# A change to a kernel

A Trainium2 kernel in raw Bass. Each change is traced through the code before it is run; then its result is given, and at the end why.

## The inputs

From the reference program:

~~~python
kernel_name = 'mk_seq_preln_d1_jaxref_r4_7795d9'
~~~

The reference program's inputs, by name, type and shape:

~~~text
L0_attn_x: float32 [16, 512, 256]
L0_attn_mask: int32 [2, 512]
L0_attn_Wq: float32 [256, 256]
L0_attn_Wk: float32 [256, 256]
L0_attn_Wv: float32 [256, 256]
L0_attn_gq: float32 [16]
L0_attn_bq: float32 [16]
L0_attn_gk: float32 [16]
L0_attn_bk: float32 [16]
L0_attn_Wo: float32 [256, 256]
L0_attn_bo: float32 [256]
L0_ffn_w_ln1: float32 [256]
L0_ffn_Wq: float32 [256, 1024]
L0_ffn_Wkva: float32 [256, 64]
L0_ffn_Wkvb: float32 [32, 512]
L0_ffn_Wo: float32 [1024, 256]
L0_ffn_w_ln2: float32 [256]
L0_ffn_Wgate: float32 [256, 8]
L0_ffn_expert_bias: float32 [8]
L0_ffn_Wg: float32 [8, 256, 128]
L0_ffn_Wu: float32 [8, 256, 128]
L0_ffn_Wd: float32 [8, 128, 256]
L0_ffn_sWg: float32 [1, 256, 128]
L0_ffn_sWu: float32 [1, 256, 128]
L0_ffn_sWd: float32 [1, 128, 256]
~~~

## The kernel

This version passes the check below. Parts that the changes do not touch are left out, as marked.

~~~python
from contextlib import ExitStack
import numpy as np
import concourse.bass as bass
from concourse import mybir
F32 = mybir.dt.float32
F32R = mybir.dt.float32r
BF16 = mybir.dt.bfloat16
ALU = mybir.AluOpType
ACT = mybir.ActivationFunctionType
AX = mybir.AxisListType
P = 128
NB, L, C = 16, 512, 256
NT = L // P
KC = C // P
H = 16
D = C // H
HP = 32
G = 4
NG = H // G
M = 1
NM = G // M
SPLITS = 6
SD = SPLITS * D
R = 32
DK = 2 * R
E, I = 8, 128
NE = E + 1
EPS = 1e-5
UNITS = NG * NT
BLOCKS = NG * NT * (NT + 1) // 2
ACT_COPIES = (False,) * 7 + (True,) * 3
ACT_COPIES_LAST = (False,) * 7 + (True, False, True)
def acts(n):
    group = len(ACT_COPIES)
    return (ACT_COPIES if n < BLOCKS - group else ACT_COPIES_LAST)[n % group]
def act_count(n):
    return sum(acts(i) for i in range(n))
ACT_BLOCKS = act_count(BLOCKS)
DVE_BLOCKS = BLOCKS - ACT_BLOCKS
ORDER = (0, 1, 2, 3)
def tile_of(u):
    return ORDER[u % NT]
def first_block(u):
    return u // NT * NT * (NT + 1) // 2 + sum(j + 1 for j in ORDER[:u % NT])
class Signal:
    def __init__(self, sem, per_batch, before=0):
        self.sem, self.per_batch, self.before = sem, per_batch, before
    def at(self, b, n):
        return b * self.per_batch + (self.before + n)
def build(nc, t):
    ctx = ExitStack()
    with ctx:
        _build(nc, ctx, t)
def _build(nc, ctx, dram):
    base = (nc.sbuf_base + 63) // 64 * 64
    place = [base]
    def at(name, shape, dt, offset):
        return nc.alloc_sbuf_tensor_at(name, shape, dt, offset=offset)
    def size(shape, dt):
        n = 2 if dt == BF16 else 4
        for s in shape[1:]:
            n *= s
        return (n + 63) // 64 * 64
    def new(name, shape, dt):
        x = at(name, shape, dt, place[0])
        place[0] += size(shape, dt)
        return x
    wqkv = new("wqkv", [P, 2, KC, 3 * C], F32R)
    woa = new("woa", [P, 2, NG, C], F32R)
    wq2 = new("wq2", [P, 2, KC, H * DK], F32R)
    wkv = new("wkv", [P, 2, KC, 3 * R], F32R)
    wob = new("wob", [P, 2, NG, C], F32R)
# ... lines 73 to 79 left out
    sinq = new("sinq", [P, NT, R], F32)
    coskt = new("coskt", [P, L], F32)
    gam = new("gam", [P, 2, D], F32)
    bet = new("bet", [P, 2, D], F32)
# ... lines 84 to 134 left out
    stk = at("stk", [P, 2, 2 * H, SPLITS, D], BF16, o + 12288)
    kf = at("kf", [P, L], F32, o)
    ka = at("ka", [P, L], F32, o + 2048)
    kb = at("kb", [P, L], F32, o + 4096)
    qf = at("qf", [P, 2, 8, DK], F32, o + 8192)
    ta = at("ta", [P, 2, 8, R], F32, o + 12288)
    tb = at("tb", [P, 2, 8, R], F32, o + 14336)
    stq = at("stq", [P, 2, 8, 2, DK], F32R, o + 16384)
    va = new("va", [P, NT, H, HP], F32)
    khh = new("khh", [P, L], F32R)
    kll = new("kll", [P, L], F32R)
    vb = new("vb", [P, NT, R], F32)
    osb = new("osb", [P, L], F32)
# ... lines 148 to 156 left out
    r_wob = new("r_wob", [R, H, C], F32)
    r_wq2 = new("r_wq2", [P, KC, H, DK], F32)
    r_kva = new("r_kva", [P, KC, 3 * R], F32)
    r_wobf = new("r_wobf", [P, NG, C], F32)
# ... lines 161 to 166 left out
    scores = ctx.enter_context(nc.psum_tensor("scores", [P, 4, 512], F32))
    bank = [scores[:, i] for i in range(4)]
    bank += [ctx.enter_context(nc.psum_tensor(f"bank{i}", [P, 512], F32))[:, :] for i in range(4, 8)]
    def sem(name):
        return ctx.enter_context(nc.semaphore(name))
# ... lines 172 to 202 left out
    kv_psum = Signal(sem("kv_psum"), 1)
    kv_copied = Signal(sem("kv_copied"), 1)
    kf_ready = Signal(sem("kf_ready"), 1)
    khh_ready = Signal(sem("khh_ready"), 1)
    kll_ready = Signal(sem("kll_ready"), 1)
    vb_psum = Signal(sem("vb_psum"), 1)
    vb_ready = Signal(sem("vb_ready"), 1)
    q_psum = Signal(sem("q_psum"), 2 * NT)
    nope_ready = Signal(sem("nope_ready"), 2 * NT)
    rot_ready = Signal(sem("rot_ready"), 2 * NT)
    rope_ready = Signal(sem("rope_ready"), 2 * NT)
    qh_ready = Signal(sem("qh_ready"), 2 * NT)
    ql_ready = Signal(sem("ql_ready"), 2 * NT)
    qt_psum = Signal(sem("qt_psum"), 4 * NT)
    qt_act = Signal(sem("qt_act"), 2 * NT)
    qt_dve = Signal(sem("qt_dve"), 2 * NT)
    s_psum = Signal(sem("s_psum"), 2 * NM * UNITS)
    negmax_ready = Signal(sem("negmax_ready"), 2 * NM * UNITS)
    prob_ready = Signal(sem("prob_ready"), 2 * G * UNITS)
    probt_psum = Signal(sem("probt_psum"), 2 * BLOCKS)
    probt_act = Signal(sem("probt_act"), 2 * ACT_BLOCKS)
    probt_dve = Signal(sem("probt_dve"), 2 * DVE_BLOCKS)
    pv_done = Signal(sem("pv_done"), 2 * UNITS)
    rsum_ready = Signal(sem("rsum_ready"), 2 * NG)
    rexp_ready = Signal(sem("rexp_ready"), 2 * NG)
    rsumt_psum = Signal(sem("rsumt_psum"), 2 * NG)
    osb_ready = Signal(sem("osb_ready"), 2 * NG)
    onm_ready = Signal(sem("onm_ready"), 2 * NG)
    oth_ready = Signal(sem("oth_ready"), 2 * NG)
    otl_ready = Signal(sem("otl_ready"), 2 * NG)
    y_psum = Signal(sem("y_psum"), 2 * NT)
    y_added = Signal(sem("y_added"), 2 * NT)
    gatet_psum = Signal(sem("gatet_psum"), 1)
    gatet_copied = Signal(sem("gatet_copied"), 1)
    gate_psum = Signal(sem("gate_psum"), 1)
    logits_ready = Signal(sem("logits_ready"), 1)
    pexp_ready = Signal(sem("pexp_ready"), 1)
    gate_up_psum = Signal(sem("gate_up_psum"), NE)
    silu_ready = Signal(sem("silu_ready"), NE)
    hid_ready = Signal(sem("hid_ready"), NE)
    hidh_ready = Signal(sem("hidh_ready"), NE)
    hidl_ready = Signal(sem("hidl_ready"), NE)
    down_psum = Signal(sem("down_psum"), 2 * NE)
    down_added = Signal(sem("down_added"), NE, before=1)
    dve_passed, pe_passed, pool_passed = sem("dve_passed"), sem("pe_passed"), sem("pool_passed")
    dve_link = sem("dve_link")
    pool_link = sem("pool_link")
    act_link = sem("act_link")
    DVE_LINKS, POOL_LINKS, ACT_LINKS = 31, 16, 4
    block = ctx.enter_context(nc.Block())
    def settle(eng, passed):
        eng.sem_inc(passed, 1)
    class Chain:
        def __init__(self, eng, semaphore, per_batch):
            self.eng, self.sem, self.per_batch = eng, semaphore, per_batch
            self.b, self.n, self.before = 0, 0, None
        def start(self, b):
            if self.before is None:
                self.before = self.n
            self.b, self.n = b, 0
        def link(self, ins):
            self.n += 1
            ins.then_inc(self.sem, 1)
            self.eng.wait_ge(self.sem, self.b * self.per_batch + ((self.before or 0) + self.n))
        def end(self, last):
            assert self.n == self.per_batch - (self.before if last else 0), (self.n, self.per_batch)
    def block_copied(b, a, n):
        if acts(n):
            return probt_act.sem, probt_act.at(b, a * ACT_BLOCKS + act_count(n + 1))
        return probt_dve.sem, probt_dve.at(b, a * DVE_BLOCKS + n + 1 - act_count(n + 1))
    XT = (xth, xtl)
    KV_STEP = 2
    TOKEN_BANK = (2, 4, 4)
    TERMS = ((0, 0), (0, 1), (1, 0))
    SPLIT = ((r_woa, woa, 0), (r_d, wd, 0), (r_qkv, wqkv, 1), (r_wq2, wq2, 2), (r_kva, wkv, 3), (r_wobf, wob, 4),
             (r_gu, wgu, 5), (r_gate, wgate, 6))
    def flat(x):
        s = [f"d{i}" for i in range(len(x.shape) - 1)]
        return x.rearrange(f"p {' '.join(s)} -> p ({' '.join(s)})")
    n_raw = [0]
    @block.sync
    def _(sp):
        def load(dst, src):
            sp.dma_start(dst, src).then_inc(raw_loaded, 16)
            n_raw[0] += 16
        for n, name in enumerate(("wq1t", "wk1t", "wv1t")):
            load(r_qkv[:, :, n * C:(n + 1) * C], dram[name].rearrange("(k p) n -> p k n", p=P))
        load(r_wqt[:, :, :], dram["wq2_nope_t"].rearrange("h j c -> j h c"))
        load(r_kvbt[:, :, :], dram["wkvb_t"].rearrange("h j r -> j h r"))
        for k in range(KC):
            load(r_wqr[:, k], dram["wq2"][k * P:(k + 1) * P].rearrange("p (h d) -> p h d", h=H)[:, :, R:DK])
        load(r_kva[:, :, 0:DK], dram["wkva"].rearrange("(k p) n -> p k n", p=P))
        load(r_wob[:, :, :], dram["wo2"].rearrange("(h d) n -> d h n", h=H)[0:R])
        for name, n in (("w_ln1", 0), ("w_ln2", 1)):
            for k in range(KC):
                load(r_ln[:, n, k:k + 1], dram[name][k * P:(k + 1) * P].rearrange("(p o) -> p o", o=1))
        for n, name in enumerate(("g", "u")):
            for k in range(KC):
                rows = slice(k * P, (k + 1) * P)
                load(r_gu[:, 0, k, n * I:(n + 1) * I], dram["sw" + name][0, rows])
                load(r_gu[:, 1:NE, k, n * I:(n + 1) * I], dram["w" + name][:, rows].rearrange("e p i -> p e i"))
        load(r_d[:, 0], dram["swd"][0])
        load(r_d[:, 1:NE], dram["wd"].rearrange("e i c -> i e c"))
        load(r_gate[:, :, :], dram["wgate"].rearrange("(k p) e -> p k e", p=P))
        load(ident[:, :], dram["ident"])
        load(ident16[:, :], dram["ident16"])
        load(mask16[:, :], dram["mask16"])
        load(below[:, :, :], dram["below"].rearrange("(o e) f -> o e f", o=1).to_broadcast([P, E, E]))
        load(cosq[:, :, :], dram["cos"].rearrange("(t p) r -> p t r", p=P))
        load(sinq[:, :, :], dram["sin"].rearrange("(t p) r -> p t r", p=P))
        load(coskt[R:2 * R], dram["cos_t"])
        load(coskt[2 * R:3 * R], dram["sin_t"])
        for n, (g_, b_) in enumerate((("gq", "bq"), ("gk", "bk"))):
            load(gam[:, n], dram[g_].rearrange("(o d) -> o d", o=1).to_broadcast([P, D]))
# ... lines 317 to 333 left out
        sp.wait_ge(out_stored.sem, 16 * (NB + 1))
    @block.gpsimd
    def _(pool):
        chain = Chain(pool, pool_link, POOL_LINKS)
        nc.gpsimd.memset(r_woa[:, :, :], 0.0).then_inc(zeroed, 1)
        nc.gpsimd.memset(expo[:, :], -0.5)
        pool.wait_ge(weights_ready, len(SPLIT))
        nc.gpsimd.memset(va[:, :, :, :], 0.0).then_inc(va_zeroed, 1)
        pool.wait_ge(va_zeroed, 1)
        def root(b, stage, n, count):
            pool.wait_ge(var_ready.sem, var_ready.at(b, count))
            nc.gpsimd.tensor_tensor(rstd[:, stage, n], var[:, stage, n], expo[:, :], ALU.pow).then_inc(rstd_ready.sem, 1)
        def spread_sums(b, a):
            for g in range(NG):
                pool.wait_ge(rsum_ready.sem, rsum_ready.at(b, a * NG + g + 1))
                if g > 0:
                    pool.wait_ge(rsumt_psum.sem, rsumt_psum.at(b, a * NG + g))
                settle(pool, pool_passed)
                nc.gpsimd.tensor_copy(rexp[:, :, :, :], rsum[:, a, g * NT:(g + 1) * NT].unsqueeze(3).to_broadcast([P, NT, G, HP])).then_inc(rexp_ready.sem, 1)
                if g == NG - 1:
                    break
                pool.wait_ge(oth_ready.sem, oth_ready.at(b, a * NG + g + 1))
                nc.gpsimd.tensor_tensor(otl[:, g], onm[:, :], oth[:, g].bitcast(F32), ALU.subtract).then_inc(otl_ready.sem, 1)
        root(0, 0, 0, 1)
        def sequence(b, last):
            chain.start(b)
            pool.wait_ge(xn_ready.sem, xn_ready.at(b, NT))
            for t in range(NT):
                nc.gpsimd.tensor_tensor(x_in[:, t], x_in[:, t], bo[:, :], ALU.add).then_inc(xb_ready.sem, 1)
            for t in range(NT):
                s = t % 2
                pool.wait_ge(root_ready.sem, root_ready.at(b, t + 1))
                y, y2, w = rq[:, s, 0], rq[:, s, 1], rq[:, s, 2]
                chain.link(nc.gpsimd.tensor_tensor(y2, y, y, ALU.mult))
                chain.link(nc.gpsimd.tensor_tensor(w, y2, ssq[:, s], ALU.mult))
                settle(pool, pool_passed)
                chain.link(nc.gpsimd.tensor_scalar(y2, w, -0.5, 1.5, ALU.mult, ALU.add))
                if t >= 2:
                    pool.wait_ge(qn_ready.sem, qn_ready.at(b, t - 1))
                nc.gpsimd.tensor_tensor(rq[:, s, 3], y, y2, ALU.mult).then_inc(rq_ready.sem, 1)
                pool.wait_ge(qn_ready.sem, qn_ready.at(b, t + 1))
                v = qn[:, s].rearrange("p (w h d) -> p w h d", w=2, h=H)
                chain.link(nc.gpsimd.tensor_tensor(v, v, gam[:, :, :].unsqueeze(2).to_broadcast([P, 2, H, D]), ALU.mult))
                nc.gpsimd.tensor_tensor(v, v, bet[:, :, :].unsqueeze(2).to_broadcast([P, 2, H, D]), ALU.add).then_inc(qhat_ready.sem, 1)
            spread_sums(b, 0)
            root(b, 1, 1, 2)
            root(b, 1, 0, 3)
            for n in range(2 * NT):
                pool.wait_ge(rot_ready.sem, rot_ready.at(b, n + 1))
                if n >= 2:
                    pool.wait_ge(ql_ready.sem, ql_ready.at(b, n - 1))
                nc.gpsimd.tensor_tensor(qf[:, n % 2, :, R:DK], ta[:, n % 2], tb[:, n % 2], ALU.add).then_inc(rope_ready.sem, 1)
            spread_sums(b, 1)
            root(b, 2, 0, 4)
            if not last:
                root(b + 1, 0, 0, 1)
            chain.end(last)
        with pool.Fori(0, NB - 1) as b:
            sequence(b, last=False)
        sequence(NB - 1, last=True)
    @block.tensor
    def _(pe):
        mm = nc.tensor.matmul
        pe.wait_ge(raw_loaded, n_raw[0])
        for k in range(KC):
            for h in range(H):
                last = mm(bank[k][:, h * R:(h + 1) * R], r_wqt[:, h, k * P:(k + 1) * P], r_kvbt[:, h], start=True, stop=True)
        for g in range(NG):
            for q in range(G):
                h = g * G + q
                last = mm(bank[2 + g // 2][q * R:(q + 1) * R, (g % 2) * C:(g % 2 + 1) * C], r_kvbt[:, h], r_wob[:, h], start=True, stop=True)
        last.then_inc(folded_psum, 1)
        pe.wait_ge(weights_ready, len(SPLIT))
        pe.wait_ge(va_zeroed, 1)
        def transpose_tokens(b, stage):
            for t in range(NT):
                pe.wait_ge(xn_ready.sem, xn_ready.at(b, stage * NT + t + 1))
                for k in range(KC):
                    ins = nc.tensor.transpose(bank[TOKEN_BANK[stage] + k][:, t * P:(t + 1) * P], xn[:, t, k * P:(k + 1) * P], ident[:, :])
                    if t == NT - 1:
                        ins.then_inc(xt_psum.sem, 1)
        def hi_split(b, stage):
            pe.wait_ge(xth_ready.sem, xth_ready.at(b, (stage + 1) * KC))
        def lo_split(b, stage):
            pe.wait_ge(xtl_ready.sem, xtl_ready.at(b, (stage + 1) * KC))
        def project_qkv(b, t):
            for out, cols, done in ((bank[t][:, :], slice(0, 2 * C), qk_psum),
                                    (bank[4 + t][:, 0:C], slice(2 * C, 3 * C), v_psum)):
                if done is v_psum and t == 0:
                    pe.wait_ge(down_added.sem, down_added.at(b, 0))
                for m, (x_, w_) in enumerate(TERMS):
                    if t == 0 and m == 2:
                        lo_split(b, 0)
                    for k in range(KC):
                        ins = mm(out, XT[x_][:, k, t * P:(t + 1) * P], wqkv[:, w_, k, cols],
                                 start=m == 0 and k == 0, stop=m == 2 and k == KC - 1)
                ins.then_inc(done.sem, 1)
# ... lines 431 to 444 left out
        def score(b, a, u, part):
            g, j = u // NT, tile_of(u)
            n = (j + 1) * P
            for q in range(M * part, M * part + M):
# ... lines 449 to 453 left out
                else:
                    m = max(n, 2 * P)
                    tok = qt[:, h, j * P:(j + 1) * P]
                    mm(bank[q][:, 0:m], tok, khh[:, 0:m], start=True, stop=False)
                    mm(bank[q][:, 0:m], tok, kll[:, 0:m], start=False, stop=False)
                ins = mm(bank[q][:, n - P:n], ident16[:, :], mask16[:, :], start=False, stop=True)
            ins.then_inc(s_psum.sem, 1)
        def transpose_prob(b, a, u):
            j = tile_of(u)
            pe.wait_ge(prob_ready.sem, prob_ready.at(b, (a * UNITS + u + 1) * G))
            for i in range(j + 1):
                n = first_block(u) + i
                if n >= 2:
                    pe.wait_ge(*block_copied(b, a, n - 2))
                for q in range(G):
                    ins = nc.tensor.transpose(bank[4 + n % 2][:, q * P:(q + 1) * P], prob[:, u % 2, q, i * P:(i + 1) * P], ident[:, :])
                ins.then_inc(probt_psum.sem, 1)
        def weigh_values(b, a, u):
            g, j = u // NT, tile_of(u)
            if u % NT == 0 and g > 0:
                pe.wait_ge(osb_ready.sem, osb_ready.at(b, a * NG + g))
            for i in range(j + 1):
                pe.wait_ge(*block_copied(b, a, first_block(u) + i))
                for q in range(G):
                    val = va[:, i, g * G + q] if a == 0 else vb[:, i]
                    ins = mm(bank[6][q * HP:(q + 1) * HP, j * P:(j + 1) * P], val, probt[:, u % 2, i, q * P:(q + 1) * P],
                             start=i == 0, stop=i == j)
            ins.then_inc(pv_done.sem, 1)
        def transpose_sums(b, a, g):
            pe.wait_ge(rexp_ready.sem, rexp_ready.at(b, a * NG + g + 1))
            if g > 0:
                pe.wait_ge(onm_ready.sem, onm_ready.at(b, a * NG + g))
            for j in range(NT):
                ins = nc.tensor.transpose(bank[7][:, ORDER[j] * P:(ORDER[j] + 1) * P], rexp[:, j].rearrange("p q r -> p (q r)"), ident[:, :])
            ins.then_inc(rsumt_psum.sem, 1)
# ... lines 489 to 506 left out
        def project_out(b, a, g):
            w = (woa, wob)[a]
            pe.wait_ge(oth_ready.sem, oth_ready.at(b, a * NG + g + 1))
            pe.wait_ge(otl_ready.sem, otl_ready.at(b, a * NG + g + 1))
            for t in range(NT):
                for m, (x_, w_) in enumerate(TERMS):
                    ins = mm(bank[t][:, 0:C], (oth, otl)[x_][:, g, t * P:(t + 1) * P], w[:, w_, g],
                             start=m == 0 and g == 0, stop=m == 2 and g == NG - 1)
                if g == NG - 1:
                    ins.then_inc(y_psum.sem, 1)
        def project_kv(b):
            for m, (x_, w_) in enumerate(TERMS):
                for k in range(KC):
                    ins = mm(bank[6][0:3 * R, :], wkv[:, w_, k], XT[x_][:, k], start=m == 0 and k == 0, stop=m == 2 and k == KC - 1)
            ins.then_inc(kv_psum.sem, 1)
        def project_q(b, n):
            t, w = divmod(n, 2)
            if n >= 4:
                pe.wait_ge(nope_ready.sem, nope_ready.at(b, n - 3))
                pe.wait_ge(rot_ready.sem, rot_ready.at(b, n - 3))
            for m, (x_, w_) in enumerate(TERMS):
                if n == 0 and m == 2:
                    lo_split(b, 1)
                for k in range(KC):
                    ins = mm(bank[n % 4][:, :], XT[x_][:, k, t * P:(t + 1) * P], wq2[:, w_, k, w * 512:(w + 1) * 512],
                             start=m == 0 and k == 0, stop=m == 2 and k == KC - 1)
            ins.then_inc(q_psum.sem, 1)
        def transpose_q(b, n):
            pe.wait_ge(qh_ready.sem, qh_ready.at(b, n + 1))
            pe.wait_ge(ql_ready.sem, ql_ready.at(b, n + 1))
            for r in range(2):
                m = 2 * n + r
                if m >= 3:
                    copied = qt_dve if (m - 3) % 2 else qt_act
                    pe.wait_ge(copied.sem, copied.at(b, (m - 3) // 2 + 1))
                for i in range(4):
                    ins = nc.tensor.transpose(bank[(4, 5, 7)[m % 3]][:, i * P:(i + 1) * P],
                                              stq[:, n % 2, 4 * r + i].rearrange("p s d -> p (s d)").bitcast(F32), ident[:, :])
                ins.then_inc(qt_psum.sem, 1)
        def gate_up(b, e):
            s = e % 2
            if e == 1:
                pe.wait_ge(logits_ready.sem, logits_ready.at(b, 1))
            if e >= 2:
                pe.wait_ge(hid_ready.sem, hid_ready.at(b, e - 1))
            for w in range(2):
                for m, (x_, w_) in enumerate(TERMS):
                    for k in range(KC):
                        ins = mm(bank[2 * s + w][:, :], wgu[:, w_, e, k, w * I:(w + 1) * I], XT[x_][:, k],
                                 start=m == 0 and k == 0, stop=m == 2 and k == KC - 1)
            ins.then_inc(gate_up_psum.sem, 1)
        def down(b, e):
            s = e % 2
            pe.wait_ge(hidh_ready.sem, hidh_ready.at(b, e + 1))
            pe.wait_ge(hidl_ready.sem, hidl_ready.at(b, e + 1))
            if e >= 2:
                pe.wait_ge(down_added.sem, down_added.at(b, e - 1))
            for t in range(NT):
                for m, (x_, w_) in enumerate(TERMS):
                    ins = mm(bank[4 + 2 * s + t // 2][:, (t % 2) * C:(t % 2 + 1) * C], (hidh, hidl)[x_][:, s, t * P:(t + 1) * P],
                             wd[:, w_, e], start=m == 0, stop=m == 2)
                if t % 2:
                    ins.then_inc(down_psum.sem, 1)
        def sequence(b, last):
            hi_split(b, 0)
            for t in range(NT):
                project_qkv(b, t)
            for t in range(NT):
                transpose_stack(b, t)
            pe.wait_ge(stackt_act.sem, stackt_act.at(b, 2 * NT))
            pe.wait_ge(stackt_dve.sem, stackt_dve.at(b, 2 * NT))
            attend(b, 0)
            transpose_tokens(b, 1)
            hi_split(b, 1)
            for n in range(2 * NT):
                project_q(b, n)
                if n == KV_STEP:
                    project_kv(b)
                if n > 1:
                    transpose_q(b, n - 2)
                if n == KV_STEP + 3:
                    pe.wait_ge(kf_ready.sem, kf_ready.at(b, 1))
                    settle(pe, pe_passed)
                    for t in range(NT):
                        ins = nc.tensor.transpose(bank[6][:, t * R:(t + 1) * R], kf[0:R, t * P:(t + 1) * P], ident[0:R, 0:R])
                    ins.then_inc(vb_psum.sem, 1)
            transpose_q(b, 2 * NT - 2)
            transpose_q(b, 2 * NT - 1)
            pe.wait_ge(qt_act.sem, qt_act.at(b, 2 * NT))
            pe.wait_ge(qt_dve.sem, qt_dve.at(b, 2 * NT))
            pe.wait_ge(kll_ready.sem, kll_ready.at(b, 1))
            pe.wait_ge(vb_ready.sem, vb_ready.at(b, 1))
            attend(b, 1)
            transpose_tokens(b, 2)
            hi_split(b, 2)
            for m, (x_, w_) in enumerate(TERMS):
                if m == 2:
                    lo_split(b, 2)
                for k in range(KC):
                    ins = mm(bank[3][0:E, :], wgate[:, w_, k], XT[x_][:, k], start=m == 0 and k == 0, stop=m == 2 and k == KC - 1)
            ins.then_inc(gatet_psum.sem, 1)
            pe.wait_ge(gatet_copied.sem, gatet_copied.at(b, 1))
            settle(pe, pe_passed)
            for t in range(NT):
                ins = nc.tensor.transpose(bank[2][:, t * E:(t + 1) * E], lgt[0:E, t * P:(t + 1) * P], ident[0:E, 0:E])
            ins.then_inc(gate_psum.sem, 1)
            gate_up(b, 0)
            for e in range(NE):
                if e + 1 < NE:
                    gate_up(b, e + 1)
                elif not last:
                    transpose_tokens(b + 1, 0)
                down(b, e)
        transpose_tokens(0, 0)
        with pe.Fori(0, NB - 1) as b:
            sequence(b, last=False)
        sequence(NB - 1, last=True)
    @block.scalar
    def _(act):
        chain = Chain(act, act_link, ACT_LINKS)
        def copy(out, in_, **k):
            return nc.scalar.activation(out, in_, ACT.Copy, **k)
        act.wait_ge(raw_loaded, n_raw[0])
        for raw, w, gains in SPLIT:
            if gains:
                act.wait_ge(scaled, gains)
            copy(w[:, 0], raw[tuple([slice(None)] * len(raw.shape))]).then_inc(hi_ready, 1)
        act.preload_act_table_set("natural_log_exp_and_others")
        def split_tokens(b, stage):
            for k in range(KC):
                act.wait_ge(xt_psum.sem, xt_psum.at(b, stage * KC + k + 1))
                copy(xth[:, k], bank[TOKEN_BANK[stage] + k][:, :]).then_inc(xth_ready.sem, 1)
        def copy_stack(b, t):
            for quad in (0, 2):
                act.wait_ge(stackt_psum.sem, stackt_psum.at(b, 4 * t + quad + 1))
                copy(qkt[:, quad * 8:(quad + 1) * 8, t * P:(t + 1) * P],
                     bank[4 + quad].bitcast(BF16)[0:SD].rearrange("p (h t) -> p h t", h=8)).then_inc(stackt_act.sem, 1)
        def exps(b, a, u, part):
            j = tile_of(u)
            n = (j + 1) * P
            act.wait_ge(negmax_ready.sem, negmax_ready.at(b, (a * UNITS + u) * NM + part + 1))
            if u >= 2:
                act.wait_ge(probt_psum.sem, probt_psum.at(b, a * BLOCKS + first_block(u - 1)))
            for q in range(M * part, M * part + M):
                nc.scalar.activation(prob[:, u % 2, q, 0:n], bank[q][:, 0:n], ACT.Exp, bias=negmax[:, a, u, q:q + 1],
                                     accum_out=sums[:, a, u, q:q + 1]).then_inc(prob_ready.sem, 1)
        def copy_block(b, a, u, i):
            n = first_block(u) + i
            act.wait_ge(probt_psum.sem, probt_psum.at(b, a * BLOCKS + n + 1))
            if u >= 2:
                act.wait_ge(pv_done.sem, pv_done.at(b, a * UNITS + u - 1))
            copy(probt[:, u % 2, i], bank[4 + n % 2][:, :]).then_inc(probt_act.sem, 1)
        def copy_out(b, a, g):
            act.wait_ge(pv_done.sem, pv_done.at(b, a * UNITS + (g + 1) * NT))
            if g > 0:
                act.wait_ge(onm_ready.sem, onm_ready.at(b, a * NG + g))
            copy(osb[:, :], bank[6][:, :]).then_inc(osb_ready.sem, 1)
        def split_out(b, a, g):
            act.wait_ge(onm_ready.sem, onm_ready.at(b, a * NG + g + 1))
            copy(oth[:, g], onm[:, :]).then_inc(oth_ready.sem, 1)
        def attend(b, a):
            for u in range(UNITS + 1):
# ... lines 669 to 685 left out
        def sequence(b, last):
            chain.start(b)
            for step in range(NT + 3):
                t = step - 1
                if 0 <= t < NT:
                    s = t % 2
                    act.wait_ge(ssq_ready.sem, ssq_ready.at(b, t + 1))
                    chain.link(nc.scalar.activation(lnv[:, s], ssq[:, s], ACT.Ln))
                    if t >= 2:
                        act.wait_ge(rq_ready.sem, rq_ready.at(b, t - 1))
                    nc.scalar.activation(rq[:, s, 0], lnv[:, s], ACT.Exp, scale=-0.5).then_inc(root_ready.sem, 1)
                t = step
                if t < NT:
                    s = t % 2
                    act.wait_ge(qk_psum.sem, qk_psum.at(b, t + 1))
                    if t >= 2:
                        act.wait_ge(ssq_ready.sem, ssq_ready.at(b, t - 1))
                    nc.scalar.activation(sq[:, s], bank[t][:, :], ACT.Square).then_inc(sq_ready.sem, 1)
                    act.wait_ge(v_psum.sem, v_psum.at(b, t + 1))
                    copy(va[:, t, :, 0:D], bank[4 + t][:, 0:C].rearrange("p (h d) -> p h d", h=H)).then_inc(v_ready.sem, 1)
                t = step - 2
                if 0 <= t < NT:
                    s = t % 2
                    act.wait_ge(qhat_ready.sem, qhat_ready.at(b, t + 1))
                    if t >= 2:
                        act.wait_ge(stackt_psum.sem, stackt_psum.at(b, 4 * (t - 1)))
                    qv = qn[:, s, 0:C].rearrange("p (h o d) -> p h o d", h=H, o=1)
                    kv = qn[:, s, C:2 * C].rearrange("p (h o d) -> p h o d", h=H, o=1)
                    copy(stk[:, s, 0:H, 0:3], qv.to_broadcast([P, H, 3, D]))
                    copy(stk[:, s, H:2 * H, 0:4:3], kv.to_broadcast([P, H, 2, D]))
                    copy(stk[:, s, H:2 * H, 5], kv[:, :, 0]).then_inc(part1_ready.sem, 1)
                if step >= 3:
                    copy_stack(b, step - 3)
            attend(b, 0)
            split_tokens(b, 1)
            for n in range(2 * NT + 3):
                if n >= 3:
                    m = 2 * (n - 3)
                    act.wait_ge(qt_psum.sem, qt_psum.at(b, m + 1))
                    copy(qt[:, 4 * (m % 4):4 * (m % 4) + 4, (m // 4) * P:(m // 4 + 1) * P],
                         bank[(4, 5, 7)[m % 3]].rearrange("p (h t) -> p h t", h=4)).then_inc(qt_act.sem, 1)
                if n < 2 * NT:
                    s = n % 2
                    act.wait_ge(q_psum.sem, q_psum.at(b, n + 1))
                    if n >= 2:
                        act.wait_ge(ql_ready.sem, ql_ready.at(b, n - 1))
                    copy(qf[:, s, :, 0:R], bank[n % 4].rearrange("p (h d) -> p h d", h=8)[:, :, 0:R]).then_inc(nope_ready.sem, 1)
                if n == KV_STEP:
                    act.wait_ge(kv_psum.sem, kv_psum.at(b, 1))
                    copy(kf[0:R], bank[6][0:R]).then_inc(kv_copied.sem, 1)
                if n == KV_STEP + 1:
                    act.wait_ge(kf_ready.sem, kf_ready.at(b, 1))
                    copy(khh[0:DK], kf[0:DK])
                    copy(khh[DK:2 * DK], kf[0:DK]).then_inc(khh_ready.sem, 1)
                if n == KV_STEP + 4:
                    act.wait_ge(vb_psum.sem, vb_psum.at(b, 1))
                    copy(vb[:, :, :], bank[6][:, 0:NT * R].rearrange("p (t r) -> p t r", t=NT)).then_inc(vb_ready.sem, 1)
                if 1 <= n <= 2 * NT:
                    act.wait_ge(rope_ready.sem, rope_ready.at(b, n))
                    act.wait_ge(nope_ready.sem, nope_ready.at(b, n))
                    if n >= 3:
                        act.wait_ge(qt_psum.sem, qt_psum.at(b, 2 * (n - 2)))
                    copy(stq[:, (n - 1) % 2, :, 0], qf[:, (n - 1) % 2]).then_inc(qh_ready.sem, 1)
            attend(b, 1)
            split_tokens(b, 2)
            act.wait_ge(gatet_psum.sem, gatet_psum.at(b, 1))
            copy(lgt[0:E], bank[3][0:E, :]).then_inc(gatet_copied.sem, 1)
            act.wait_ge(logits_ready.sem, logits_ready.at(b, 1))
            nc.scalar.activation(pexp[:, :, :], lsh[:, :, :], ACT.Exp).then_inc(pexp_ready.sem, 1)
            for e in range(NE):
                s = e % 2
                act.wait_ge(gate_up_psum.sem, gate_up_psum.at(b, e + 1))
                nc.scalar.activation(sg[:, s], bank[2 * s][:, :], ACT.Silu).then_inc(silu_ready.sem, 1)
                act.wait_ge(hid_ready.sem, hid_ready.at(b, e + 1))
                if e >= 2:
                    act.wait_ge(down_psum.sem, down_psum.at(b, 2 * (e - 1)))
                copy(hidh[:, s], hid[:, s]).then_inc(hidh_ready.sem, 1)
            act.preload_act_table_set("natural_log_exp_and_others")
            if not last:
                split_tokens(b + 1, 0)
            chain.end(last)
        split_tokens(0, 0)
        with act.Fori(0, NB - 1) as b:
            sequence(b, last=False)
        sequence(NB - 1, last=True)
    @block.vector
    def _(dve):
        chain = Chain(dve, dve_link, DVE_LINKS)
        tt, ts, stt = nc.vector.tensor_tensor, nc.vector.tensor_scalar, nc.vector.scalar_tensor_tensor
        def scale(*ins):
            ins[-1].then_inc(scaled, 1)
# ... lines 777 to 781 left out
        for k in range(KC):
            v = r_qkv[:, k, 0:2 * C].rearrange("p (h d) -> p h d", d=D)
            ins = tt(v, v, r_sum[:, k].unsqueeze(2).to_broadcast([P, 2 * H, D]), ALU.subtract)
        scale(ins)
        dve.wait_ge(folded_psum, 1)
        for k in range(KC):
            gain = r_ln[:, 0, k:k + 1]
            ts(r_wq2[:, k, :, 0:R], bank[k].rearrange("p (h r) -> p h r", h=H), gain, DK ** -0.5, ALU.mult, ALU.mult)
            ins = ts(r_wq2[:, k, :, R:DK], r_wqr[:, k], gain, DK ** -0.5, ALU.mult, ALU.mult)
        scale(ins)
        for k in range(KC):
            ins = ts(r_kva[:, k, 0:DK], r_kva[:, k, 0:DK], r_ln[:, 0, k:k + 1], None, ALU.mult)
        ins.then_inc(centred, 1)
        dve.wait_ge(centred, 3)
        ts(r_kva[:, :, DK:DK + R:2], r_kva[:, :, R + 1:DK:2], -1.0, None, ALU.mult)
        scale(nc.vector.tensor_copy(r_kva[:, :, DK + 1:DK + R:2], r_kva[:, :, R:DK:2]))
        for g in range(NG):
            ins = nc.vector.tensor_copy(r_wobf[:, g], bank[2 + g // 2][:, (g % 2) * C:(g % 2 + 1) * C])
# ... lines 800 to 806 left out
        for n, (raw, w, _) in enumerate(SPLIT):
            dve.wait_ge(hi_ready, n + 1)
            raw_ = raw[tuple([slice(None)] * len(raw.shape))]
            tt(flat(w[:, 1]), flat(raw_), flat(w[:, 0]).bitcast(F32), ALU.subtract).then_inc(weights_ready, 1)
        def tile_stats(stage, src, t):
            return nc.vector.bn_stats(stats[:, stage, t], src[:, t])
        def moments(stage, last):
            chain.link(last)
            settle(dve, dve_passed)
            for t in range(NT):
                ins = nc.vector.bn_aggr(mv[:, stage, t], stats[:, stage, t])
            chain.link(ins)
        def split_tokens(b, stage):
            for k in range(KC):
                dve.wait_ge(xth_ready.sem, xth_ready.at(b, stage * KC + k + 1))
                tt(xtl[:, k], bank[TOKEN_BANK[stage] + k][:, :], xth[:, k].bitcast(F32), ALU.subtract).then_inc(xtl_ready.sem, 1)
        def copy_stack(b, t):
            for quad in (1, 3):
                dve.wait_ge(stackt_psum.sem, stackt_psum.at(b, 4 * t + quad + 1))
                nc.vector.tensor_copy(qkt[:, quad * 8:(quad + 1) * 8, t * P:(t + 1) * P],
                                      bank[4 + quad].bitcast(BF16)[0:SD].rearrange("p (h t) -> p h t", h=8)).then_inc(stackt_dve.sem, 1)
        def copy_q(b, n):
            m = 2 * n + 1
            dve.wait_ge(qt_psum.sem, qt_psum.at(b, m + 1))
            nc.vector.tensor_copy(qt[:, 4 * (m % 4):4 * (m % 4) + 4, (m // 4) * P:(m // 4 + 1) * P],
                                  bank[(4, 5, 7)[m % 3]].rearrange("p (h t) -> p h t", h=4)).then_inc(qt_dve.sem, 1)
        def maxima(b, a, u, part):
            n = (tile_of(u) + 1) * P
            dve.wait_ge(s_psum.sem, s_psum.at(b, (a * UNITS + u) * NM + part + 1))
            nc.vector.tensor_reduce(negmax[:, a, u, M * part:M * part + M], scores[:, M * part:M * part + M, 0:n], axis=AX.X,
                                    op=ALU.max, negate=True).then_inc(negmax_ready.sem, 1)
        def copy_block(b, a, u, i):
            n = first_block(u) + i
            dve.wait_ge(probt_psum.sem, probt_psum.at(b, a * BLOCKS + n + 1))
            if u >= 2:
                dve.wait_ge(pv_done.sem, pv_done.at(b, a * UNITS + u - 1))
            nc.vector.tensor_copy(probt[:, u % 2, i], bank[4 + n % 2][:, :]).then_inc(probt_dve.sem, 1)
        def invert_sums(b, a, g):
            dve.wait_ge(prob_ready.sem, prob_ready.at(b, (a * UNITS + (g + 1) * NT) * G))
            nc.vector.reciprocal(rsum[:, a, g * NT:(g + 1) * NT], sums[:, a, g * NT:(g + 1) * NT]).then_inc(rsum_ready.sem, 1)
        def normalise_out(b, a, g):
            dve.wait_ge(rsumt_psum.sem, rsumt_psum.at(b, a * NG + g + 1))
            dve.wait_ge(osb_ready.sem, osb_ready.at(b, a * NG + g + 1))
            if g > 0:
                dve.wait_ge(otl_ready.sem, otl_ready.at(b, a * NG + g))
            tt(onm[:, :], bank[7][:, :], osb[:, :], ALU.mult).then_inc(onm_ready.sem, 1)
        def attend(b, a):
# ... lines 854 to 867 left out
            dve.wait_ge(oth_ready.sem, oth_ready.at(b, (a + 1) * NG))
            tt(otl[:, NG - 1], onm[:, :], oth[:, NG - 1].bitcast(F32), ALU.subtract).then_inc(otl_ready.sem, 1)
        def add_out(b, a, to, residual):
            for t in range(NT + 1):
                if t < NT:
                    dve.wait_ge(y_psum.sem, y_psum.at(b, a * NT + t + 1))
                    tt(to[:, t], bank[t][:, 0:C], residual[:, t], ALU.add).then_inc(y_added.sem, 1)
                if t > 0:
                    dve.wait_ge(y_added.sem, y_added.at(b, a * NT + t))
                    ins = tile_stats(a + 1, to, t - 1)
            moments(a + 1, ins)
        def first_stats(b, t):
            if t == 0:
                dve.wait_ge(x_loaded.sem, x_loaded.at(b, 16))
            return tile_stats(0, x_in, t)
        def first_variance(b, ins):
            moments(0, ins)
            ts(var[:, 0, 0], mv[:, 0, :, 1], EPS, None, ALU.add).then_inc(var_ready.sem, 1)
        def first_norm(b, t):
            if t == 0:
                dve.wait_ge(rstd_ready.sem, rstd_ready.at(b, 1))
            ts(xn[:, t], x_in[:, t], mv[:, 0, t, 0:1], rstd[:, 0, 0, t:t + 1], ALU.subtract, ALU.mult).then_inc(xn_ready.sem, 1)
        def sequence(b, last):
            chain.start(b)
            for step in range(NT + 3):
                t = step
                if t < NT:
                    s = t % 2
                    dve.wait_ge(sq_ready.sem, sq_ready.at(b, t + 1))
                    chain.link(nc.vector.reduce_sum(ssq[:, s], sq[:, s].rearrange("p (h d) -> p h d", d=D), axis=AX.X))
                    ts(ssq[:, s], ssq[:, s], 1.0 / D, EPS, ALU.mult, ALU.add).then_inc(ssq_ready.sem, 1)
                t = step - 1
                if 0 <= t < NT:
# ... lines 901 to 904 left out
                t = step - 2
                if 0 <= t < NT:
                    s = t % 2
                    dve.wait_ge(part1_ready.sem, part1_ready.at(b, t + 1))
                    rv = res1[:, s].rearrange("p (h d) -> p h d", d=D)
                    chain.link(tt(rv, qn[:, s].rearrange("p (h d) -> p h d", d=D), stk[:, s, :, 0], ALU.subtract))
                    nc.vector.tensor_copy(stk[:, s, 0:H, 3:5], rv[:, 0:H].unsqueeze(2).to_broadcast([P, H, 2, D]))
                    chain.link(nc.vector.tensor_copy(stk[:, s, H:2 * H, 1:5:3], rv[:, H:2 * H].unsqueeze(2).to_broadcast([P, H, 2, D])))
                    tt(stk[:, s, 0:H, 5], rv[:, 0:H], stk[:, s, 0:H, 3], ALU.subtract)
                    tt(stk[:, s, H:2 * H, 2], rv[:, H:2 * H], stk[:, s, H:2 * H, 1], ALU.subtract).then_inc(stack_ready.sem, 1)
                if step >= 3:
                    copy_stack(b, step - 3)
            attend(b, 0)
            dve.wait_ge(xb_ready.sem, xb_ready.at(b, NT))
            dve.wait_ge(out_stored.sem, out_stored.at(b, 16))
            add_out(b, 0, x1, x_in)
            ts(var[:, 1, 1], mv[:, 1, :, 1], 1.0 + EPS, EPS * EPS, ALU.mult, ALU.add).then_inc(var_ready.sem, 1)
            ts(var[:, 1, 0], mv[:, 1, :, 1], EPS, None, ALU.add).then_inc(var_ready.sem, 1)
            dve.wait_ge(rstd_ready.sem, rstd_ready.at(b, 2))
            for t in range(NT):
                ts(xn[:, t], x1[:, t], mv[:, 1, t, 0:1], rstd[:, 1, 1, t:t + 1], ALU.subtract, ALU.mult).then_inc(xn_ready.sem, 1)
            dve.wait_ge(rstd_ready.sem, rstd_ready.at(b, 3))
            for t in range(NT):
                ts(xp[:, t], x1[:, t], mv[:, 1, t, 0:1], rstd[:, 1, 0, t:t + 1], ALU.subtract, ALU.mult)
            split_tokens(b, 1)
            for n in range(2 * NT + 3):
                if n >= 3:
                    copy_q(b, n - 3)
                if n < 2 * NT:
                    s, t = n % 2, n // 2
                    dve.wait_ge(nope_ready.sem, nope_ready.at(b, n + 1))
                    if n >= 2:
                        dve.wait_ge(rope_ready.sem, rope_ready.at(b, n - 1))
                    qv = bank[n % 4].rearrange("p (h d) -> p h d", h=8)
                    tt(ta[:, s], qv[:, :, R:DK], cosq[:, t:t + 1].to_broadcast([P, 8, R]), ALU.mult)
                    tt(tb[:, s, :, 0:R:2], qv[:, :, R + 1:DK:2], sinq[:, t:t + 1, 0:R:2].to_broadcast([P, 8, R // 2]), ALU.mult)
                    tt(tb[:, s, :, 1:R:2], qv[:, :, R:DK:2], sinq[:, t:t + 1, 1:R:2].to_broadcast([P, 8, R // 2]), ALU.mult).then_inc(rot_ready.sem, 1)
                if n == KV_STEP:
                    dve.wait_ge(kv_copied.sem, kv_copied.at(b, 1))
                    tt(ka[R:2 * R], bank[6][R:2 * R], coskt[R:2 * R], ALU.mult)
                    chain.link(tt(kb[R:2 * R], bank[6][2 * R:3 * R], coskt[2 * R:3 * R], ALU.mult))
                    tt(kf[R:2 * R], ka[R:2 * R], kb[R:2 * R], ALU.add).then_inc(kf_ready.sem, 1)
                if n == KV_STEP + 2:
                    dve.wait_ge(khh_ready.sem, khh_ready.at(b, 1))
                    tt(kll[0:DK], kf[0:DK], khh[0:DK].bitcast(F32), ALU.subtract)
                    tt(kll[DK:2 * DK], kf[0:DK], khh[0:DK].bitcast(F32), ALU.subtract).then_inc(kll_ready.sem, 1)
                if 1 <= n <= 2 * NT:
                    dve.wait_ge(qh_ready.sem, qh_ready.at(b, n))
                    s = (n - 1) % 2
                    tt(stq[:, s, :, 1], qf[:, s], stq[:, s, :, 0].bitcast(F32), ALU.subtract).then_inc(ql_ready.sem, 1)
            attend(b, 1)
            add_out(b, 1, xp, xp)
            chain.link(tt(var[:, 2, 0], mv[:, 2, :, 0], mv[:, 2, :, 0], ALU.mult))
            stt(var[:, 2, 0], var[:, 2, 0], EPS, mv[:, 2, :, 1], ALU.add, ALU.add).then_inc(var_ready.sem, 1)
            dve.wait_ge(rstd_ready.sem, rstd_ready.at(b, 4))
            for t in range(NT):
                ts(xn[:, t], xp[:, t], rstd[:, 2, 0, t:t + 1], None, ALU.mult).then_inc(xn_ready.sem, 1)
            split_tokens(b, 2)
            chain.link(tt(x1[:, :, :], x1[:, :, :], xp[:, :, :], ALU.add))
            dve.wait_ge(gate_psum.sem, gate_psum.at(b, 1))
            chain.link(tt(lg[:, :, :], bank[2][:, 0:NT * E].rearrange("p (t e) -> p t e", t=NT),
                          ebias[:, :].unsqueeze(1).to_broadcast([P, NT, E]), ALU.add))
            chain.link(nc.vector.tensor_reduce(lmax[:, :], lg[:, :, :], axis=AX.X, op=ALU.max, negate=True))
            tt(lsh[:, :, :], lg[:, :, :], lmax[:, :].unsqueeze(2).to_broadcast([P, NT, E]), ALU.add).then_inc(logits_ready.sem, 1)
            dve.wait_ge(pexp_ready.sem, pexp_ready.at(b, 1))
            other = pexp[:, :, :].unsqueeze(2).to_broadcast([P, NT, E, E])
            own = pexp[:, :, :].unsqueeze(3).to_broadcast([P, NT, E, E])
            tt(cmp1[:, :, :, :], other, own, ALU.is_gt)
            chain.link(tt(cmp2[:, :, :, :], other, own, ALU.is_equal))
            chain.link(tt(cmp2[:, :, :, :], cmp2[:, :, :, :], below[:, :, :].unsqueeze(1).to_broadcast([P, NT, E, E]), ALU.mult))
            chain.link(tt(cmp1[:, :, :, :], cmp1[:, :, :, :], cmp2[:, :, :, :], ALU.add))
            chain.link(nc.vector.reduce_sum(rank[:, :, :], cmp1[:, :, :, :], axis=AX.X))
            chain.link(stt(chosen[:, :, :], rank[:, :, :], 1.5, pexp[:, :, :], ALU.is_lt, ALU.mult))
            chain.link(nc.vector.reduce_sum(den[:, :], chosen[:, :, :], axis=AX.X))
            chain.link(nc.vector.reciprocal(rden[:, :], den[:, :]))
            chain.link(tt(comb[:, :, :], chosen[:, :, :], rden[:, :].unsqueeze(2).to_broadcast([P, NT, E]), ALU.mult))
            FIRST = 2
            for e in range(NE + 1):
                s = e % 2
                if e < NE:
                    dve.wait_ge(silu_ready.sem, silu_ready.at(b, e + 1))
                    tt(hid[:, s], bank[2 * s + 1][:, :], sg[:, s], ALU.mult).then_inc(hid_ready.sem, 1)
                    dve.wait_ge(hidh_ready.sem, hidh_ready.at(b, e + 1))
                    if e >= 2:
                        dve.wait_ge(down_psum.sem, down_psum.at(b, 2 * (e - 1)))
                    tt(hidl[:, s], hid[:, s], hidh[:, s].bitcast(F32), ALU.subtract).then_inc(hidl_ready.sem, 1)
                if e > 0:
                    if e > 1:
                        dve.wait_ge(down_added.sem, down_added.at(b, e - 1))
                    for half in range(2):
                        dve.wait_ge(down_psum.sem, down_psum.at(b, 2 * (e - 1) + half + 1))
                        for t in (2 * half, 2 * half + 1):
                            y = bank[4 + 2 * (1 - s) + half][:, (t % 2) * C:(t % 2 + 1) * C]
                            if e == 1:
                                ins = tt(x1[:, t], y, x1[:, t], ALU.add)
                            else:
                                ins = stt(x1[:, t], y, comb[:, t, e - 2:e - 1], x1[:, t], ALU.mult, ALU.add)
                    ins.then_inc(down_added.sem, 1)
                if not last:
# ... lines 1004 to 1025 left out
def kernel(**inputs):
# ... lines 1027 to 1037 left out
    arrays = {
# ... lines 1039 to 1041 left out
        "wq2": a["ffn_Wq"],
        "wq2_nope_t": f(a["ffn_Wq"].reshape(C, H, DK)[:, :, :R].transpose(1, 2, 0)),
        "wkva": a["ffn_Wkva"],
        "wkvb_t": f(a["ffn_Wkvb"].reshape(R, H, R).transpose(1, 2, 0)),
# ... lines 1046 to 1056 left out
    for name, v in arrays.items():
        dram[name] = nc.dram_tensor(f"in_{name}", v.shape, mybir.dt.from_np(v.dtype), kind="ExternalInput").ap()
    dram["x"] = dram["x_rows"].rearrange("(n l) c -> n l c", l=L)
    dram["out"] = nc.dram_tensor("out_rows", (NB * L, C), F32, kind="ExternalOutput").ap()
# ... lines 1061 to 1064 left out
~~~

## The check

Each version is built for the chip and then run in the instruction-level simulator with its race detector on. The run must end, and the outputs must be finite and agree with the reference within bounds. A version can fail by a data race, a semaphore race, a deadlock, NaN or inf, wrong values, a read of memory that it has not written, or a refusal by the build. The simulator fills memory that was never written with NaN and refuses most reads of bytes that still belong to an earlier tile.

## Change 1, to the kernel above

~~~diff
--- before.py
+++ after.py
@@ -248,7 +248,7 @@
     dve_link = sem("dve_link")
     pool_link = sem("pool_link")
     act_link = sem("act_link")
-    DVE_LINKS, POOL_LINKS, ACT_LINKS = 31, 16, 4
+    DVE_LINKS, POOL_LINKS, ACT_LINKS = 30, 19, 4
     block = ctx.enter_context(nc.Block())
     def settle(eng, passed):
         eng.sem_inc(passed, 1)
@@ -271,7 +271,7 @@
             return probt_act.sem, probt_act.at(b, a * ACT_BLOCKS + act_count(n + 1))
         return probt_dve.sem, probt_dve.at(b, a * DVE_BLOCKS + n + 1 - act_count(n + 1))
     XT = (xth, xtl)
-    KV_STEP = 2
+    KV_STEP = 1
     TOKEN_BANK = (2, 4, 4)
     TERMS = ((0, 0), (0, 1), (1, 0))
     SPLIT = ((r_woa, woa, 0), (r_d, wd, 0), (r_qkv, wqkv, 1), (r_wq2, wq2, 2), (r_kva, wkv, 3), (r_wobf, wob, 4),
@@ -383,6 +383,22 @@
                 if n >= 2:
                     pool.wait_ge(ql_ready.sem, ql_ready.at(b, n - 1))
                 nc.gpsimd.tensor_tensor(qf[:, n % 2, :, R:DK], ta[:, n % 2], tb[:, n % 2], ALU.add).then_inc(rope_ready.sem, 1)
+                if KV_STEP < n != KV_STEP + 4:
+                    pool.wait_ge(rope_ready.sem, rope_ready.at(b, n + 1))
+                if n == KV_STEP + 1:
+                    pool.wait_ge(kv_copied.sem, kv_copied.at(b, 1))
+                    chain.link(nc.gpsimd.tensor_tensor(ka[R:2 * R], kf[R:2 * R], coskt[R:2 * R], ALU.mult))
+                if n == KV_STEP + 2:
+                    chain.link(nc.gpsimd.tensor_tensor(kb[R:2 * R], kf[2 * R:3 * R], coskt[2 * R:3 * R], ALU.mult))
+                if n == KV_STEP + 3:
+                    nc.gpsimd.tensor_tensor(kf[R:2 * R], ka[R:2 * R], kb[R:2 * R], ALU.add).then_inc(kf_ready.sem, 1)
+                    pool.wait_ge(kf_ready.sem, kf_ready.at(b, 1))
+                if n == KV_STEP + 5:
+                    pool.wait_ge(khh_ready.sem, khh_ready.at(b, 1))
+                    chain.link(nc.gpsimd.tensor_tensor(kll[0:DK], kf[0:DK], khh[0:DK].bitcast(F32), ALU.subtract))
+                if n == KV_STEP + 6:
+                    nc.gpsimd.tensor_tensor(kll[DK:2 * DK], kf[0:DK], khh[0:DK].bitcast(F32), ALU.subtract).then_inc(kll_ready.sem, 1)
+                    pool.wait_ge(kll_ready.sem, kll_ready.at(b, 1))
             spread_sums(b, 1)
             root(b, 2, 0, 4)
             if not last:
@@ -585,7 +601,7 @@
                 if n > 1:
                     transpose_q(b, n - 2)
                 if n == KV_STEP + 3:
-                    pe.wait_ge(kf_ready.sem, kf_ready.at(b, 1))
+                    pe.wait_ge(kv_copied.sem, kv_copied.at(b, 1))
                     settle(pe, pe_passed)
                     for t in range(NT):
                         ins = nc.tensor.transpose(bank[6][:, t * R:(t + 1) * R], kf[0:R, t * P:(t + 1) * P], ident[0:R, 0:R])
@@ -732,8 +748,8 @@
                     copy(qf[:, s, :, 0:R], bank[n % 4].rearrange("p (h d) -> p h d", h=8)[:, :, 0:R]).then_inc(nope_ready.sem, 1)
                 if n == KV_STEP:
                     act.wait_ge(kv_psum.sem, kv_psum.at(b, 1))
-                    copy(kf[0:R], bank[6][0:R]).then_inc(kv_copied.sem, 1)
-                if n == KV_STEP + 1:
+                    copy(kf[0:3 * R], bank[6][0:3 * R]).then_inc(kv_copied.sem, 1)
+                if n == KV_STEP + 4:
                     act.wait_ge(kf_ready.sem, kf_ready.at(b, 1))
                     copy(khh[0:DK], kf[0:DK])
                     copy(khh[DK:2 * DK], kf[0:DK]).then_inc(khh_ready.sem, 1)
@@ -939,15 +955,6 @@
                     tt(ta[:, s], qv[:, :, R:DK], cosq[:, t:t + 1].to_broadcast([P, 8, R]), ALU.mult)
                     tt(tb[:, s, :, 0:R:2], qv[:, :, R + 1:DK:2], sinq[:, t:t + 1, 0:R:2].to_broadcast([P, 8, R // 2]), ALU.mult)
                     tt(tb[:, s, :, 1:R:2], qv[:, :, R:DK:2], sinq[:, t:t + 1, 1:R:2].to_broadcast([P, 8, R // 2]), ALU.mult).then_inc(rot_ready.sem, 1)
-                if n == KV_STEP:
-                    dve.wait_ge(kv_copied.sem, kv_copied.at(b, 1))
-                    tt(ka[R:2 * R], bank[6][R:2 * R], coskt[R:2 * R], ALU.mult)
-                    chain.link(tt(kb[R:2 * R], bank[6][2 * R:3 * R], coskt[2 * R:3 * R], ALU.mult))
-                    tt(kf[R:2 * R], ka[R:2 * R], kb[R:2 * R], ALU.add).then_inc(kf_ready.sem, 1)
-                if n == KV_STEP + 2:
-                    dve.wait_ge(khh_ready.sem, khh_ready.at(b, 1))
-                    tt(kll[0:DK], kf[0:DK], khh[0:DK].bitcast(F32), ALU.subtract)
-                    tt(kll[DK:2 * DK], kf[0:DK], khh[0:DK].bitcast(F32), ALU.subtract).then_inc(kll_ready.sem, 1)
                 if 1 <= n <= 2 * NT:
                     dve.wait_ge(qh_ready.sem, qh_ready.at(b, n))
                     s = (n - 1) % 2
~~~

### Trace

1. Hunks in order.
- Hunk 1: `DVE_LINKS` 31 to 30, `POOL_LINKS` 16 to 19; semaphores `dve_link`, `pool_link`.
- Hunk 2: `KV_STEP` 2 to 1; moves `project_kv` (bank 6), the `vb` transposes and the ACT copies.
- Hunk 3: Pool takes the key rotation and split: `ka`, `kb`, `kf`, `coskt`, `khh`, `kll`; waits on `rope_ready`, `kv_copied`, `khh_ready`, `kf_ready`, `kll_ready`; three `chain.link`.
- Hunk 4: PE waits on `kv_copied` instead of `kf_ready` before transposing `kf[0:R]` into bank 6.
- Hunk 5: ACT copies `kf[0:3 * R]`; the `khh` copies move to n = `KV_STEP + 4`.
- Hunk 6: the DVE blocks go, with their waits on `kv_copied` and `khh_ready` and one link.

2. Do the link counts hold? Pool had 4 links per t over NT = 4, which is 16; three more give 19. DVE loses one link, 31 to 30. Both `chain.end` asserts are met.

3. Pool loop with `KV_STEP` = 1, n = 0..7. `KV_STEP < n != KV_STEP + 4` is true for n = 2, 3, 4, 6, 7. So: n=2 `ka`, n=3 `kb`, n=4 `kf[32:64]`, n=6 `kll[0:64]`, n=7 `kll[64:128]`. Every new instruction follows a wait on the completion of the `qf` add before it, and is followed by a link or a wait on its own semaphore. `kf_ready` and `kll_ready` are still raised once per batch, matching `Signal(..., 1)`; `rope_ready.at(b, n + 1)` is met only by Pool's own in-order increments.

4. Who writes the new operands first? `kf[32:96]`: ACT at n=1, behind `act.wait_ge(kv_psum...)`; `project_kv` writes `bank[6][0:3 * R, :]`, 96 partitions by 512, so the copy reads written PSUM only. Pool waits `kv_copied` at n=2 before `ka`; `kb` at n=3 comes later on the same queue. `coskt[R:2 * R]` and `coskt[2 * R:3 * R]` are loaded at the start. `ka[32:64]` and `kb[32:64]` are linked before the add reads them. The add overwrites `kf[32:64]`, read by the `ka` instruction, whose link completed at n=2. No Pool operand is in PSUM.

5. Are the start partitions legal?
- `ka`: inputs 32 and 32, output 32.
- `kb`: `kf[2 * R:3 * R]` and `coskt[2 * R:3 * R]`, both 64, 32 partitions, output 32.
- `kf`: inputs 32 and 32.
- `kll`: inputs 0 and 0, 64 partitions, output 0, then 64.

The Trainium skill, "VectorE: DVE Perf Modes", states that the compiler back end refuses a `tensor_tensor` whose SBUF inputs start on different partitions; each pair here starts alike. Two outputs start in another quadrant than their inputs. The Trainium skill, "GPSIMD Engine Reference", says each core works on its own 16 partitions for ordinary compute and warns that consecutive Pool instructions do not order the cores; the link after `kb` covers that ordering. Whether a Pool output may be shifted by 32 or 64 partitions, the Trainium skill does not say. This stays open as a build risk. The F32R output `kll` has the same form as Pool's write of `otl`, which `project_out` feeds to `mm` beside F32R weights; the declaration of `otl` is left out.

6. Is bank 6 ordered?
- `project_kv` now follows `project_q(b, 1)`. `lo_split(b, 1)` is waited at n=0, so `xtl` is ready. The last reader of bank 6 is `copy_out` of attention 0, followed through `osb_ready`, `onm_ready`, `oth_ready`, `y_psum`, `xn_ready` to `transpose_tokens(b, 1)` on PE.
- PE n=4 writes `bank[6][:, 0:128]` after `kv_copied`. With the DVE block gone, ACT's copy is the only reader, and the wait names it.
- These transposes read `kf[0:32]`; Pool writes only `kf[32:64]`, disjoint partitions.
- ACT n=5 reads bank 6 after `vb_psum`; PE waits `vb_ready` before `attend(b, 1)`.

The removal of the `kf_ready` wait therefore leaves no pair unordered here.

7. Does `khh` wait for both halves of `kf[0:64]`? ACT n=5 waits `kf_ready`, raised by Pool n=4, which comes after Pool's wait on `kv_copied`; so ACT's own write of `kf[0:32]` is complete. Pool n=6 waits `khh_ready`, attached to the second copy, and reads `khh[0:DK]` from the first copy of the same strict FIFO queue. PE waits `kll_ready` before the scores; that increment follows the linked first half and the `khh_ready` wait, so `khh` and `kll` are whole.

8. Can the new waits form a cycle? Each step is traced to what it needs.
- ACT n=1: `kv_psum`, issued by PE at n=1 with no wait on ACT beyond `hi_split`.
- Pool n=2: `rot_ready` 3, `ql_ready` 1, `kv_copied`. DVE n=1 gives `ql_ready` 1 after `qh_ready` 1, at the end of ACT n=1.
- Pool n=4: `rot_ready` 5 from DVE n=4, `ql_ready` 3 from DVE n=3. DVE n=4 needs `copy_q(1)` with `qt_psum` 4 (PE n=3), `nope_ready` 5 (ACT n=4), `rope_ready` 3. ACT n=4 ends on `rope_ready` 4, from Pool n=3.
- ACT n=5, before `kf_ready`: `qt_psum` 5 from `transpose_q(b, 2)` at PE n=4, `q_psum` 6 from PE n=5, `ql_ready` 4 from DVE n=4. PE n=4 needs `qh_ready` 3, `ql_ready` 3, `qt_dve` 1, `qt_act` 2 (ACT n=4), `kv_copied`. None of these needs ACT n=5, and neither does Pool n=4.
- Pool n=6: `rot_ready` 7 needs `nope_ready` 7 from ACT n=6, already past the `khh` copies. ACT n=6 ends on `rope_ready` 6, from Pool n=5.
- Pool n=7: `rot_ready` 8 needs `rope_ready` 6, `nope_ready` 8 and `qt_psum` 10; ACT n=7 waits `rope_ready` 7, raised at Pool n=6 before its `khh_ready` wait. ACT n=8 waits `rope_ready` 8, raised first thing in Pool n=7.

Every wait points to an earlier step, so the phase runs to its end.

9. Do the aliased bytes change hands safely? `kf`, `ka`, `kb` sit at `o`, `o + 2048`, `o + 4096`, 2048 bytes each, below `qf` at `o + 8192`. Some of the other tensors placed from `o` are declared in lines left out. On entry, ACT's copy follows `kv_psum`, hence all of attention 0 by step 6, and Pool follows `kv_copied`. On exit, the last reads of `kf` are Pool n=7 and the PE transposes; PE waits `kll_ready` and `vb_ready` before any score, and `exps` and `maxima` hang on `s_psum`. `khh` and `kll` of batch b+1 are written after `kv_psum` of b+1, which follows batch b's score matmuls on PE.

10. Are the values the same? The fp32 copy through `kf` hands Pool the same numbers that DVE read from bank 6, rows 32..63 times cosine and rows 64..95 times sine. `kf[64:96]` holds extra data that only `kb` reads. The arithmetic is the same multiply, add and subtract in fp32.

11. Weighing. Counts, waits and bank 6 close in steps 2 to 9, and no fault is certain on any schedule. The riskiest new access is PE's overwrite of bank 6 and read of `kf[0:R]`, closed by `pe.wait_ge(kv_copied.sem, kv_copied.at(b, 1))`. The open point is the partition-shifted Pool output in `kb[R:2 * R]` and `kll[DK:2 * DK]`; a refusal there would be met first, at the build. Nothing printed shows such a refusal, so the version is expected to pass, with that risk lowering the odds.

Verdict before the run: it passes the check (chance of passing: 66 in 100).

### Result

The version passed the check.

## Why change 1 passed

A near version failed with a data race:

~~~text
RaceCondition: Serialization hazard (Pool instruction with Q7 core 2 reading SBUF partitions 32-47 then Pool instruction with Q7 core 0 reading SBUF partitions 32-47): the earlier instruction is Pool instruction #50 and engine Pool is only synchronized with Pool instructions through #48 when the current instruction issues; two Q7 cores both reading, or both writing, the same 16 SBUF partitions at the same time can corrupt data and hang the Pool engine (seen on trn2 hardware). Make the Pool engine wait for the earlier instruction's completion before it issues the current one.
Earlier instruction:
[cut]
~~~

From that version to this one:

~~~diff
--- before.py
+++ after.py
@@ -249,5 +249,5 @@
     pool_link = sem("pool_link")
     act_link = sem("act_link")
-    DVE_LINKS, POOL_LINKS, ACT_LINKS = 30, 17, 4
+    DVE_LINKS, POOL_LINKS, ACT_LINKS = 30, 19, 4
     block = ctx.enter_context(nc.Block())
     def settle(eng, passed):
@@ -384,16 +384,20 @@
                     pool.wait_ge(ql_ready.sem, ql_ready.at(b, n - 1))
                 nc.gpsimd.tensor_tensor(qf[:, n % 2, :, R:DK], ta[:, n % 2], tb[:, n % 2], ALU.add).then_inc(rope_ready.sem, 1)
+                if KV_STEP < n != KV_STEP + 4:
+                    pool.wait_ge(rope_ready.sem, rope_ready.at(b, n + 1))
                 if n == KV_STEP + 1:
                     pool.wait_ge(kv_copied.sem, kv_copied.at(b, 1))
-                    nc.gpsimd.tensor_tensor(ka[R:2 * R], kf[R:2 * R], coskt[R:2 * R], ALU.mult)
+                    chain.link(nc.gpsimd.tensor_tensor(ka[R:2 * R], kf[R:2 * R], coskt[R:2 * R], ALU.mult))
                 if n == KV_STEP + 2:
                     chain.link(nc.gpsimd.tensor_tensor(kb[R:2 * R], kf[2 * R:3 * R], coskt[2 * R:3 * R], ALU.mult))
                 if n == KV_STEP + 3:
                     nc.gpsimd.tensor_tensor(kf[R:2 * R], ka[R:2 * R], kb[R:2 * R], ALU.add).then_inc(kf_ready.sem, 1)
+                    pool.wait_ge(kf_ready.sem, kf_ready.at(b, 1))
                 if n == KV_STEP + 5:
                     pool.wait_ge(khh_ready.sem, khh_ready.at(b, 1))
-                    nc.gpsimd.tensor_tensor(kll[0:DK], kf[0:DK], khh[0:DK].bitcast(F32), ALU.subtract)
+                    chain.link(nc.gpsimd.tensor_tensor(kll[0:DK], kf[0:DK], khh[0:DK].bitcast(F32), ALU.subtract))
                 if n == KV_STEP + 6:
                     nc.gpsimd.tensor_tensor(kll[DK:2 * DK], kf[0:DK], khh[0:DK].bitcast(F32), ALU.subtract).then_inc(kll_ready.sem, 1)
+                    pool.wait_ge(kll_ready.sem, kll_ready.at(b, 1))
             spread_sums(b, 1)
             root(b, 2, 0, 4)
~~~

The change puts five partition-sliced instructions on Pool among the full-width `qf` adds. The most fragile place is each boundary between two such neighbours.

The near version's message states the rule: two Q7 cores both reading, or both writing, the same 16 SBUF partitions at once is a hazard, so Pool must wait for the earlier instruction's completion. The Trainium skill, "GPSIMD Engine Reference", warns only of reading what another core wrote. The message has core 0 reading partitions 32-47.

The message names no lines. The pair is likely the `qf` add at n=2 (core 2) and the `ka[R:2 * R]` multiply, which starts at partition 32 and had only the `kv_copied` wait before it.

`pool.wait_ge(rope_ready.sem, rope_ready.at(b, n + 1))` closes that boundary for n = 2, 3, 4, 6, 7, the five steps with a new instruction. The two added links and the waits on `kf_ready` and `kll_ready` close the boundary after four of them, and the link after `kb`, which the near version already had, closes the fifth; dropping the added ones alone was not run. In the kernel before the change this work ran on DVE, so Pool's loop held only full-width adds. Behaviour on the chip was not run.

The trace in hindsight. Step 3 decided it: every new Pool instruction has a completion wait before it and a link or own-semaphore wait after it. The trace recorded this without knowing the read-against-read rule, and step 11 named bank 6 as the riskiest access, where the near version points to the Pool neighbours. The result settles the doubt of steps 5 and 11: the build accepts the shifted outputs `kb[R:2 * R]` and `kll[DK:2 * DK]` and the F32R output. Step 5 (`otl`), step 6 (the end of `attend`) and step 9 (tensors placed from `o`, `attend`) rested partly on left-out lines.

To carry over. When work on a partition slice that starts above 0 moves onto Pool beside full-width Pool instructions, check that each such instruction has a completion wait on the Pool instruction before it and that the next one waits for it, even where the two share no tensor.
